# A change to a kernel

A Trainium2 kernel in raw Bass. Each change is traced through the code before it is run; then its result is given, and at the end why.

## The inputs

The reference program's inputs, by name, type and shape:

~~~text
x: float32 [16, 100, 128]
ctx_1024: float32 [16, 1444, 128]
mask_BxSxS2_ik0: int32 [16, 100, 1444]
mask_Bx1x1xS2_ik0: int32 [16, 1, 1, 1444]
L0_xattn_W: float32 [128, 128]
L0_xattn_b: float32 [128]
L0_ffn_routers: float32 [4, 128, 16]
L0_ffn_W1: float32 [16, 128, 512]
L0_ffn_W2: float32 [16, 512, 128]
L1_xattn_wq: float32 [128, 128]
L1_xattn_bq: float32 [128]
L1_xattn_wk: float32 [128, 128]
L1_xattn_bk: float32 [128]
L1_xattn_wv: float32 [128, 128]
L1_xattn_bv: float32 [128]
L1_xattn_wo: float32 [128, 128]
L1_xattn_bo: float32 [128]
L1_ffn_W_r: float32 [128, 128]
L1_ffn_W_k: float32 [128, 128]
L1_ffn_W_v: float32 [128, 128]
L1_ffn_mu_r: float32 [128]
L1_ffn_mu_k: float32 [128]
L2_xattn_wq: float32 [128, 128]
L2_xattn_bq: float32 [128]
L2_xattn_wk: float32 [128, 128]
L2_xattn_bk: float32 [128]
L2_xattn_wv: float32 [128, 128]
L2_xattn_bv: float32 [128]
L2_xattn_wo: float32 [128, 128]
L2_xattn_bo: float32 [128]
L2_ffn_router_w: float32 [128, 64]
L2_ffn_router_b: float32 [64]
L2_ffn_w1: float32 [64, 128, 32]
L2_ffn_b1: float32 [64, 32]
L2_ffn_w2: float32 [64, 32, 128]
L2_ffn_b2: float32 [64, 128]
L2_ffn_sw1: float32 [2, 128, 256]
L2_ffn_sb1: float32 [2, 256]
L2_ffn_sw2: float32 [2, 256, 128]
L2_ffn_sb2: float32 [2, 128]
L3_xattn_Wq: float32 [128, 128]
L3_xattn_bq: float32 [128]
L3_xattn_Wkv: float32 [128, 256]
L3_xattn_bkv: float32 [256]
L3_xattn_Wproj: float32 [128, 128]
L3_xattn_bproj: float32 [128]
L3_xattn_gq: float32 [8]
L3_xattn_gk: float32 [8]
L3_ffn_Wg: float32 [128, 8]
L3_ffn_W1: float32 [8, 128, 512]
L3_ffn_b1: float32 [8, 512]
L3_ffn_W2: float32 [8, 512, 128]
L3_ffn_b2: float32 [8, 128]
~~~

## The kernel

This version passes the check below. Parts that the changes do not touch are left out, as marked.

~~~python
from contextlib import ExitStack
import concourse.bass as bass
from concourse import mybir
F32 = mybir.dt.float32
F32R = mybir.dt.float32r
I32 = mybir.dt.int32
U32 = mybir.dt.uint32
ALU = mybir.AluOpType
ACT = mybir.ActivationFunctionType
X = mybir.AxisListType.X
B, SQ, D = 16, 100, 128
SK = 1444
NT = B * SQ
KT = (SK + 127) // 128
KLAST = SK - 128 * (KT - 1)
H, HD = 16, 8
GH = 4
GROUPS = H // GH
GQ = GH * SQ
TG = 4
BG = B // TG
NTG = NT // TG
E0, FF, L0 = 16, 512, 4
FC = FF // 128
# ... lines 25 to 28 left out
E2, H2, K2 = 64, 32, 8
HC2 = E2 * H2 // 128
ES, HS2 = 2, 256
SC2 = ES * HS2 // 128
# ... lines 33 to 46 left out
    def done(self, ins):
        ins.then_inc(self.sem, 1)
        self.n += 1
        self.eng.wait_ge(self.sem, self.base + self.n)
# ... lines 51 to 62 left out
    def sb(self, name, shape, dtype=F32):
        return self.stack.enter_context(self.nc.sbuf_tensor(f"{self.tag}_{name}", shape, dtype))
    def ps(self, name, shape):
        return self.stack.enter_context(self.nc.psum_tensor(f"{self.tag}_{name}", shape, F32))
# ... lines 67 to 69 left out
    def sems(self, names):
        return [self.sem(n) for n in names.split()]
    def block(self):
        return self.stack.enter_context(self.nc.Block())
def setup(nc, k, ins):
    with Scope(nc, "setup") as c:
        x_in, filled, cut, made = c.sems("x_in filled cut made")
        block = c.block()
        @block.sync
        def _(sp):
            sp.dma_start(k.x[:, :, :], ins["x"].rearrange("b q d -> q b d")).then_inc(x_in, 16)
            sp.wait_ge(x_in, 16)
# ... lines 82 to 113 left out
        def _(dve):
            dve.wait_ge(made, 1)
            ch = Chain(dve, made)
            ch.n = 1
            ch.done(dve.tensor_reduce(k.groupmask[:, :], k.headmask[:, :].rearrange("p (g j) -> p j g", j=GH), X, ALU.add))
            ch.done(dve.tensor_reduce(k.first[:, :], k.inhead[:, :, :], X, ALU.add))
            ch.done(dve.tensor_scalar(k.negident[:, :], k.ident[0:H, 0:H], -1.0, None, ALU.mult))
def layernorm(nc, k, tag, rows_to=None, loads=None, fills=None):
    with Scope(nc, tag) as c:
        centred = c.sb("centred", [SQ, B, D])
        square = c.sb("square", [SQ, B, D]) if rows_to is None else rows_to
        total, mean, spread, var, std, inv = (c.sb(n, [SQ, B]) for n in "total mean spread var std inv".split())
        turned = c.ps("turned", [128, TG, 512])
        step, centred_ready, squared, var_ready, std_ready, xn_ready, turned_ready, copied = c.sems(
            "step centred squared var std xn turned copied")
        halves = [slice(h * B // 2, (h + 1) * B // 2) for h in range(2)]
        block = c.block()
        if loads is not None:
            @block.sync
            def _(sp):
                loads(sp)
        if fills is not None:
            @block.gpsimd
            def _(pool):
                fills(pool)
# ... lines 139 to 158 left out
        def _(pe):
            for g in range(TG):
                pe.wait_ge(xn_ready, g + 1)
                for j in range(BG):
                    last = pe.transpose(turned[:, g, j * SQ:(j + 1) * SQ], square[:, g * BG + j, :], k.ident[0:SQ, 0:SQ])
                last.then_inc(turned_ready, 1)
        @block.scalar
        def _(act):
            act.preload_act_table(ACT.Sqrt)
            for h, s in enumerate(halves):
                act.wait_ge(centred_ready, h + 1)
                act.activation(square[:, s, :], centred[:, s, :], ACT.Square).then_inc(squared, 1)
            for h, s in enumerate(halves):
                act.wait_ge(var_ready, h + 1)
                act.activation(std[:, s], var[:, s], ACT.Sqrt).then_inc(std_ready, 1)
            for g in range(TG):
                act.wait_ge(turned_ready, g + 1)
                act.copy(k.xnT[:, g * NTG:(g + 1) * NTG], turned[:, g, 0:NTG]).then_inc(copied, 1)
def l0_attention(nc, k, m, ins):
    with Scope(nc, "l0a") as c:
        w = c.sb("w", [128, D])
        bias = c.sb("b", [128, 1])
        (w_in,) = c.sems("w_in")
        def loads(sp):
# ... lines 183 to 191 left out
        logits = c.sb("logits", [SQ, 2, SK])
        probs = c.sb("probs", [SQ, 2, SK])
        probsT = c.sb("probsT", [128, 2, KT, SQ])
        negmax = c.sb("negmax", [SQ, 2])
        total = c.sb("total", [SQ, 2])
        inv = c.sb("inv", [SQ, 2])
        ps = c.ps("ps", [128, 2, 3 * 512])
        py = c.ps("py", [128, 2, 512])
# ... lines 200 to 204 left out
        q1_ready, scored, masked, maxed, exped, turned, kept, outed, added, step = c.sems(
            "q1_ready scored masked maxed exped turned kept outed added step")
        block = c.block()
# ... lines 208 to 350 left out
PAIRS = 2
PC = 2 * (HD + 1)
VC = GROUPS * PAIRS * PC
UNITS = KT * GROUPS
SPAN = 3
SLOTS = UNITS // SPAN
NP = 6
# ... lines 358 to 362 left out
class KeyMaker:
    ROUND = B // L0
    KU = 12
    HALF = KT // 2
    RING = 4
    def __init__(self, nc, o, store, ins):
        self.store, self.ins = store, ins
# ... lines 370 to 379 left out
        self.w_in, self.filled = o.sems("kw_in filled")
# ... lines 381 to 387 left out
    def loads(self, sp):
# ... lines 389 to 407 left out
    def values_act(self, act, b, t, bank):
# ... lines 409 to 412 left out
        at = (t % self.HALF) * VC
        act.copy(self.vst[:, half % 2, :, at:at + VC].rearrange("p n (h e) -> p n h e", e=HD + 1)[:, :, :, 0:HD],
                 bank[:, 0:3 * D].rearrange("p (n h e) -> p n h e", n=3, e=HD)).then_inc(self.v_kept, 1)
    def values_sp(self, sp, b):
        for part in range(2):
            half = 2 * b + part
            sp.wait_ge(self.v_kept, b * KT + (part + 1) * self.HALF)
            at = part * self.HALF * VC
# ... lines 421 to 447 left out
    def keys_act(self, act, b, banks):
# ... lines 449 to 454 left out
        def keep(layer, ci, x):
# ... lines 456 to 459 left out
            act.activation(self.made[:, self.place(b, layer), a:a + m], banks[self.BANK[x]][:, 0:m], ACT.Identity,
                           bias=self.cols[:, layer - 1:layer]).then_inc(self.k_kept, 1)
# ... lines 462 to 513 left out
    def keys_sp(self, sp, b):
        def out(layer):
# ... lines 516 to 519 left out
            at = self.place(b, layer)
# ... lines 521 to 529 left out
def heads_attention(nc, k, ins, layer, store):
    masked, normed = layer == 2, layer == 3
    with Scope(nc, f"a{layer}") as c:
# ... lines 533 to 541 left out
        w_in, wo_in, cols_in, cleared, stack_made = c.sems("w_in wo_in cols_in cleared stack_made")
# ... lines 543 to 555 left out
        def loads(sp):
# ... lines 557 to 571 left out
        def fills(pool):
# ... lines 573 to 576 left out
            for h in range(H):
                g, p, j = h // GH, h % GH // 2, h % 2
                at = 32 * g + (HD + 1) * j
# ... lines 580 to 590 left out
        probs = c.sb("probs", [128, NP, SPAN * GQ])
# ... lines 592 to 594 left out
        own = c.sb("own", [128, PAIRS, SQ])
# ... lines 596 to 622 left out
        bias_full, prod_ready, bound_full, flag_ready, parted = c.sems("bias_full prod_ready bound_full flag_ready parted")
        scored, exped, mixed, qstack_ready = c.sems("scored exped mixed qstack_ready")
        numer_free, own_ready, den_full, att_ready, y_full, added = c.sems(
            "numer_free own_ready den_full att_ready y_full added")
        counted, v_kept = c.sems("counted v_kept")
        max_full, max_free, turned, shift_ready, row_ready = c.sems("max_full max_free turned shift_ready row_ready")
        d_step, f_step, a_step, m_step = c.sems("d_step f_step a_step m_step")
        block = c.block()
# ... lines 631 to 633 left out
        def _(sp):
            for b in range(1, B):
                for half in range(2):
                    sp.wait_ge(k_low, 2 * b - 1 + half)
                    load_keys(sp, b, half)
                if b >= 2:
                    sp.wait_ge(mixed, (b - 1) * KT)
                    load_values(sp, b)
        @block.tensor
        def _(pe):
# ... lines 644 to 656 left out
            for n in range(TG * GROUPS):
                at, g = divmod(n, GROUPS)
# ... lines 659 to 664 left out
                to = score[:, (n % 6) * 512:(n % 6) * 512 + NTG]
# ... lines 666 to 691 left out
            def maxima(b):
# ... lines 693 to 698 left out
                for h in range(H):
                    pe.wait_ge(max_free, b * H + h + 1)
                    g = h // GH
                    for a, m in KCHUNKS:
                        at = (h % 2) * 1536 + a
# ... lines 704 to 713 left out
            def scores(b, s, shifted):
# ... lines 715 to 717 left out
                for i in range(SPAN):
                    t, g = divmod(s * SPAN + i, GROUPS)
                    to = slot_ps[:, n % 2, i, 0:GQ]
# ... lines 721 to 771 left out
        def _(act):
# ... lines 773 to 792 left out
            for n in range(0, TG * GROUPS, 2):
                at, g = divmod(n, GROUPS)
# ... lines 795 to 807 left out
        def _(dve):
# ... lines 809 to 853 left out
            for n in range(1, TG * GROUPS, 2):
                at, g = divmod(n, GROUPS)
                dve.wait_ge(stacked, n + 1)
                dve.tensor_copy(qrep[:, g, at * BG:(at + 1) * BG, :],
                                score[:, (n % 6) * 512:(n % 6) * 512 + NTG].rearrange("p (b q) -> p b q", q=SQ)).then_inc(rep_dve, 1)
            for half in range(2):
                dve.wait_ge(k_high, half + 1)
                low = kstack[64:128, 0, half * KHALF:(half + 1) * KHALF]
                dve.tensor_tensor(low, kraw[64:128, half, :], low.bitcast(F32), ALU.subtract).then_inc(k_low, 1)
# ... lines 863 to 872 left out
            def low_keys(b, half):
                dve.wait_ge(k_high, 2 * b + half + 1)
                low = kstack[64:128, b % 2, half * KHALF:(half + 1) * KHALF]
                dve.tensor_tensor(low, kraw[64:128, half, :], low.bitcast(F32), ALU.subtract).then_inc(k_low, 1)
# ... lines 877 to 887 left out
            def mask_values(b):
                dve.wait_ge(v_in[b % 2], 16 * (b // 2) + 16)
                dve.tensor_tensor(v[:, b % 2, :, :], v[:, b % 2, :, :],
                                  keep[:, b, :].unsqueeze(2).to_broadcast([128, KT, VC]), ALU.mult).then_inc(v_kept, 1)
            def maxima(b):
                if b:
                    dve.wait_ge(scored, b * SLOTS)
                if masked:
                    dve.tensor_copy(batchrow[:, :], k.ident[0:B, b:b + 1].to_broadcast([B, GQ])).then_inc(row_ready, 1)
# ... lines 897 to 900 left out
                dve.wait_ge(turned, b + 1)
                dve.tensor_tensor(shift[:, :, :], misc[0:H, 0:SQ].unsqueeze(1).to_broadcast([H, H, SQ]),
                                  k.negident[:, :].unsqueeze(2).to_broadcast([H, H, SQ]), ALU.mult).then_inc(shift_ready, 1)
            def batches(shifted):
# ... lines 905 to 917 left out
                if shifted:
                    dve.sem_inc(max_free, 2)
                dve.wait_ge(bias_full, 1)
                fin.done(dve.tensor_tensor(bo[:, :], bo[:, :], misc[0:SQ, 0:D], ALU.add))
                fin.done(dve.tensor_tensor(k.x[:, :, :], k.x[:, :, :], bo[:, :].unsqueeze(1).to_broadcast([SQ, B, D]), ALU.add))
                dve.sem_inc(biased, 1)
                for b in range(B + 1):
# ... lines 925 to 928 left out
                    if b:
                        dve.wait_ge(mixed, b * KT)
                        fin.done(dve.tensor_scalar(own[:, :, :], numer_[:, :, 0, :], k.first[:, 0:1], None, ALU.mult))
                        dve.scalar_tensor_tensor(own[:, :, :], numer_[:, :, 1, :], k.first[:, 1:2], own[:, :, :],
                                                 ALU.mult, ALU.add).then_inc(own_ready, 1)
                        dve.wait_ge(own_ready, b)
                        dve.sem_inc(numer_free, 1)
                    if b + 1 < B:
                        high_keys(b + 1, 0)
                    if b:
                        dve.wait_ge(den_full, b)
                        fin.done(dve.reciprocal(rden[:, :, :], misc[:, 0:PAIRS * SQ].rearrange("r (p q) -> r p q", p=PAIRS)))
                        dve.tensor_tensor(att[:, :, :], own[:, :, :], rden[:, :, :], ALU.mult).then_inc(att_ready, 1)
# ... lines 942 to 944 left out
                    if b:
                        dve.wait_ge(y_full, b)
                        dve.tensor_tensor(k.x[:, b - 1, :], k.x[:, b - 1, :], misc[0:SQ, 256:256 + D], ALU.add).then_inc(added, 1)
# ... lines 948 to 951 left out
                dve.wait_ge(added, B)
            dve.wait_ge(numer_free, 1)
            dve.wait_ge(flag_ready, 1)
            dve.sem_inc(parted, 1)
# ... lines 956 to 960 left out
def softmax_rows(dve, act_done, ch, logits, top, e, total, inv, probs, exp_ready, exped, E):
    wide = lambda a: a.unsqueeze(2).to_broadcast([SQ, B, E])
    ch.done(dve.tensor_reduce(top[:, :], logits[:, :, :], X, ALU.max))
    dve.tensor_tensor(e[:, :, :], logits[:, :, :], wide(top[:, :]), ALU.subtract).then_inc(exp_ready, 1)
    dve.wait_ge(exped, act_done)
    ch.done(dve.tensor_reduce(total[:, :], e[:, :, :], X, ALU.add))
    ch.done(dve.reciprocal(inv[:, :], total[:, :]))
    ch.done(dve.tensor_tensor(probs[:, :, :], e[:, :, :], wide(inv[:, :]), ALU.mult))
def first_largest(dve, ch, k, values, top, hit, onehot, E):
    wide = lambda a: a.unsqueeze(2).to_broadcast([SQ, B, E])
    back = k.backwards[0:SQ, 0:E].unsqueeze(1).to_broadcast([SQ, B, E])
    ch.done(dve.tensor_reduce(top[:, :], values[:, :, :], X, ALU.max))
    ch.done(dve.tensor_tensor(hit[:, :, :], values[:, :, :], wide(top[:, :]), ALU.is_equal))
    ch.done(dve.tensor_tensor(hit[:, :, :], hit[:, :, :], back, ALU.mult))
    best = k.best
    ch.done(dve.tensor_reduce(best[:, :], hit[:, :, :], X, ALU.max))
    ch.done(dve.tensor_tensor(onehot[:, :, :], wide(best[:, :]), back, ALU.is_equal))
def l1_ffn(nc, k, ins):
    with Scope(nc, "f1") as c:
        w = c.sb("w", [128, 3, D])
        mu = c.sb("mu", [128, 4])
        (w_in,) = c.sems("w_in")
        def loads(sp):
            for n, name in enumerate(("W_rT", "W_kT", "W_vT")):
                sp.dma_start(w[:, n, :], ins[name]).then_inc(w_in, 16)
            sp.dma_start(mu[:, 0:1], ins["mu_r"]).then_inc(w_in, 16)
            sp.dma_start(mu[:, 1:2], ins["mu_k"]).then_inc(w_in, 16)
        layernorm(nc, k, "ln1f", loads=loads)
        xr = c.sb("xr", [128, B, SQ])
        xk = c.sb("xk", [128, B, SQ])
        act_k = c.sb("act_k", [128, NT])
        sq_k = c.sb("sq_k", [128, NT])
        gate = c.sb("gate", [SQ, B, D])
        part = c.sb("part", [SQ, B, D])
        ps = c.ps("ps", [128, TG, 512])
        pv = c.ps("pv", [128, TG, 512])
        k_full, relued, squared, r_full, gated, v_full, step = c.sems(
            "k_full relued squared r_full gated v_full step")
        block = c.block()
        @block.vector
        def _(dve):
            ch = Chain(dve, step)
            xn = k.xnT[:, :].rearrange("p (b q) -> p b q", q=SQ)
            dve.wait_ge(w_in, 80)
            ch.done(dve.tensor_scalar(mu[:, 2:4], mu[:, 0:2], -1.0, 1.0, ALU.mult, ALU.add))
            for n, t in ((1, xk), (0, xr)):
                ch.done(dve.tensor_scalar(t[:, :, :], xn, mu[:, n:n + 1], None, ALU.mult))
                ch.done(dve.scalar_tensor_tensor(t[:, :, 1:SQ], xn[:, :, 0:SQ - 1], mu[:, 2 + n:3 + n],
                                                 t[:, :, 1:SQ], ALU.mult, ALU.add))
            for g in range(TG):
                dve.wait_ge(relued, g + 1)
                dve.tensor_tensor(sq_k[:, g * NTG:(g + 1) * NTG], act_k[:, g * NTG:(g + 1) * NTG],
                                  act_k[:, g * NTG:(g + 1) * NTG], ALU.mult).then_inc(squared, 1)
            for g in range(TG):
                dve.wait_ge(v_full, g + 1)
                dve.wait_ge(gated, g + 1)
                s = slice(g * BG, (g + 1) * BG)
                ch.done(dve.tensor_tensor(part[:, s, :], gate[:, s, :],
                                          pv[0:SQ, g, :].rearrange("q (b d) -> q b d", d=D), ALU.mult))
                ch.done(dve.tensor_tensor(k.x[:, s, :], k.x[:, s, :], part[:, s, :], ALU.add))
        @block.tensor
        def _(pe):
            pe.wait_ge(step, 3)
            for g in range(TG):
                pe.matmul(ps[:, g, 0:NTG], w[:, 1, :], xk[:, g * BG:(g + 1) * BG, :],
                          start=True, stop=True).then_inc(k_full, 1)
            pe.wait_ge(step, 5)
            for g in range(TG):
                pe.wait_ge(relued, g + 1)
                for j in range(BG):
                    last = pe.matmul(ps[0:SQ, g, j * D:(j + 1) * D], xr[:, g * BG + j, :], w[:, 0, :],
                                     start=True, stop=True)
                last.then_inc(r_full, 1)
            for g in range(TG):
                pe.wait_ge(squared, g + 1)
                for j in range(BG):
                    b = g * BG + j
                    last = pe.matmul(pv[0:SQ, g, j * D:(j + 1) * D], sq_k[:, b * SQ:(b + 1) * SQ], w[:, 2, :],
                                     start=True, stop=True)
                last.then_inc(v_full, 1)
        @block.scalar
        def _(act):
            for g in range(TG):
                act.wait_ge(k_full, g + 1)
                act.activation(act_k[:, g * NTG:(g + 1) * NTG], ps[:, g, 0:NTG], ACT.Relu).then_inc(relued, 1)
            for g in range(TG):
                act.wait_ge(r_full, g + 1)
# ... lines 1048 to 1209 stand in the diff
        self.w2 = o.sb("w2", [128, 2, FC, D])
        self.b1 = o.sb("b1", [128, 2, FC])
        self.loaded = o.sems("w_in0 w_in1")
        self.ins = ins
    def load(self, sp, e, j):
        ins = self.ins
        sp.dma_start(self.w1[:, j, :], ins["L3_W1"][e]).then_inc(self.loaded[j], 16)
        sp.dma_start(self.w2[:, j, :, :], ins["L3_W2"][e].rearrange("(c p) d -> p c d", p=128)).then_inc(self.loaded[j], 16)
        sp.dma_start(self.b1[:, j, :], ins["L3_b1"][e]).then_inc(self.loaded[j], 16)
def all_experts(nc, k, experts, E, func, gates, acc):
    with Scope(nc, "f3d") as c:
        w1, w2, b1, w_in = experts.w1, experts.w2, experts.b1, experts.loaded
        own = c.sb("own", [SQ, 2, B])
        hidden = c.sb("hidden", [128, 2, FC, NTG])
        ph = c.ps("ph", [128, 4, 512])
        py = c.ps("py", [128, 2, 512])
        h_full, h_ready, y_full, y_added, own_ready, step = c.sems(
            "h_full h_ready y_full y_added own_ready step")
        block = c.block()
        HALVES = E // 2
        @block.sync
        def _(sp):
            with sp.Fori(1, HALVES) as i:
                for j in range(2):
                    sp.wait_ge(y_full, TG * (2 * i + j) - TG + 2)
                    experts.load(sp, 2 * i + j, j)
        W_IN = 48
        @block.tensor
        def _(pe):
            def up(e, i, j, g):
                s = TG * e + g
                if g == 0:
                    pe.wait_ge(w_in[j], W_IN * i + W_IN)
                for ci in range(FC):
                    pe.wait_ge(h_ready, FC * s + ci + 1)
                    pe.matmul(ph[:, ci, 0:NTG], w1[:, j, ci * 128:(ci + 1) * 128], k.xnT[:, g * NTG:(g + 1) * NTG],
                              start=True, stop=True).then_inc(h_full, 1)
            def down(e, j, g, prev=0):
                s = TG * e + g - prev
                pe.wait_ge(h_ready, FC * s + 2 * FC)
                pe.wait_ge(y_added, s + 1)
                gg = (g - prev) % TG
                for jb in range(BG):
                    for ci in range(FC):
                        last = pe.matmul(py[0:SQ, gg % 2, jb * D:(jb + 1) * D], hidden[:, gg % 2, ci, jb * SQ:(jb + 1) * SQ],
                                         w2[:, j, ci, :], start=(ci == 0), stop=(ci == FC - 1))
                last.then_inc(y_full, 1)
            up(0, 0, 0, 0)
            for g in range(1, TG):
                up(0, 0, 0, g)
                down(0, 0, g, 1)
            up(1, 0, 1, 0)
            down(1, 0, 0, 1)
            for g in range(1, TG):
                up(1, 0, 1, g)
                down(1, 1, g, 1)
            with pe.Fori(1, HALVES) as i:
                for j in range(2):
                    for g in range(TG):
                        up(2 * i + j, i, j, g)
                        down(2 * i + j, j if g else 1 - j, g, 1)
            down(E, 1, 0, 1)
        @block.scalar
        def _(act):
            act.sem_inc(h_ready, FC)
            act.preload_act_table(func)
            def ups(e, i, j):
                act.wait_ge(w_in[j], W_IN * i + W_IN)
                for g in range(TG):
                    s = TG * e + g
                    act.wait_ge(y_full, s + 1)
                    for ci in range(FC):
                        act.wait_ge(h_full, FC * s + ci + 1)
                        act.activation(hidden[:, g % 2, ci, :], ph[:, ci, 0:NTG], func,
                                       bias=b1[:, j, ci:ci + 1]).then_inc(h_ready, 1)
            act.sem_inc(y_full, 2)
            with act.Fori(0, HALVES) as i:
# ... lines 1287 to 1289 left out
        def _(dve):
            dve.sem_inc(y_added, 2)
            def adds(e, j):
                dve.tensor_copy(own[:, j, :], gates[:, :, e]).then_inc(own_ready, 1)
                dve.wait_ge(own_ready, e + 1)
                for g in range(TG):
                    s = TG * e + g
                    dve.wait_ge(y_full, s + 3)
                    for jb in range(BG):
                        b = g * BG + jb
                        dve.scalar_tensor_tensor(acc[:, b, :], py[0:SQ, g % 2, jb * D:(jb + 1) * D], own[:, j, b:b + 1],
                                                 acc[:, b, :], ALU.mult, ALU.add).then_inc(step, 1)
                    dve.wait_ge(step, s * BG + BG)
                    dve.sem_inc(y_added, 1)
            with dve.Fori(0, HALVES) as i:
                adds(2 * i, 0)
                adds(2 * i + 1, 1)
def l0_round(nc, k, m, maker, ins, layer):
    rows_, router = m.rows, m.router
    with Scope(nc, f"f0r{layer}") as c:
# ... lines 1310 to 1315 left out
        earlier = c.sb("earlier", [SQ, E0, E0])
        first, end = c.sb("first", [SQ, E0]), c.sb("end", [SQ, E0])
# ... lines 1318 to 1322 left out
        top, best, total, gate = (c.sb(n, [SQ, B]) for n in "top best total gate".split())
# ... lines 1324 to 1326 left out
        w1 = c.sb("w1", [128, 2, FF])
        hidden = c.sb("hidden", [128, 2, FC, 128])
        ph = c.ps("ph", [128, 2, 512])
        py = c.ps("py", [128, 2, 512])
        pt = c.ps("pt", [128, 2, 512])
        pr = c.ps("pr", [128, 2, 512])
        (routed, exp_ready, exped, scanned, counted, slot_ready, expert_ready, sorted_, turned, xsT_ready,
# ... lines 1334 to 1337 left out
        block = c.block()
        xs_in = c.sems(" ".join(f"xs_in{i}" for i in range(BLOCKS // GB)))
        fetched = c.sems(" ".join(f"fetched{g}" for g in range(TG)))
        more = layer < L0 - 1
# ... lines 1342 to 1358 left out
        def choose(ch, dve, s, scores):
            n = s.stop - s.start
            wide = lambda a: a.unsqueeze(2).to_broadcast([SQ, n, E0])
            back = k.backwards[0:SQ, 0:E0].unsqueeze(1).to_broadcast([SQ, n, E0])
            ch.done(dve.tensor_reduce(top[:, s], scores, X, ALU.max))
            ch.done(dve.tensor_tensor(hit[:, s, :], scores, wide(top[:, s]), ALU.is_equal))
            ch.done(dve.tensor_tensor(hit[:, s, :], hit[:, s, :], back, ALU.mult))
            ch.done(dve.tensor_reduce(best[:, s], hit[:, s, :], X, ALU.max))
            ch.done(dve.tensor_tensor(m.onehot[:, :, s].rearrange("q e b -> q b e"), wide(best[:, s]), back, ALU.is_equal))
            ch.done(dve.tensor_tensor(m.shifted[:, s, :], scores, wide(top[:, s]), ALU.subtract))
        @block.sync
        def _(sp):
            if layer == 0:
                for e in range(E0):
                    sp.dma_start(m.w1[:, e, :], ins["L0_W1"][e]).then_inc(m.up_in, 16)
# ... lines 1374 to 1385 left out
        def _(pool):
            if layer == 0:
                for e in range(E0):
                    pool.dma_start(m.w2[:, e, :, :], ins["L0_W2"][e].rearrange("(c p) d -> p c d", p=128)).then_inc(m.weights_in, 16)
            pool.wait_ge(slot_ready, 1)
            if layer == 0:
                pool.wait_ge(m.cleared, 16 * -(-BLOCKS * 128 // NT))
# ... lines 1393 to 1409 left out
        def _(pe):
# ... lines 1411 to 1459 left out
            def up(s, j):
                pe.wait_ge(w1_ready, s + 1)
                pe.wait_ge(silued, s + 1)
                pe.wait_ge(xsT_ready, s // GB + 1)
                for ci in range(FC):
                    last = pe.matmul(ph[:, j, ci * 128:(ci + 1) * 128], w1[:, j, ci * 128:(ci + 1) * 128],
                                     xsT[:, s // GB % 2, s % GB, :], start=True, stop=True)
                last.then_inc(up_full, 1)
            def down(s, j):
                pe.wait_ge(silued, s + 1 + C)
                pe.wait_ge(ys_ready, s + 1)
                pe.sem_inc(parted, 1)
                ex = pe.value_load(expert[0:1, s:s + 1] if isinstance(s, int) else expert[0:1, bass.ds(s, 1)],
                                   min_val=0, max_val=E0 - 1)
                for ci in range(FC):
                    last = pe.matmul(py[:, j, 0:D], hidden[:, j, ci, :], m.w2[:, bass.ds(ex, 1), ci, :],
                                     start=(ci == 0), stop=(ci == FC - 1))
                last.then_inc(down_full, 1)
            def group(i, head, tail):
                for n in range(GB):
                    s = i * GB + n
                    up(s, n % 2)
                    if not (head and n == 0):
                        down(s - 1, (n - 1) % 2)
                    if s < len(late) * KT:
                        values_between(s)
                    if n == 1 and not tail:
                        turn(i + 1)
                if tail:
                    down(BLOCKS - 1, (BLOCKS - 1) % 2)
            def turn(i):
                pe.wait_ge(xs_in[i], 16)
                if i >= 2:
                    pe.wait_ge(xsT_ready, i - 1)
                for n in range(GB):
                    last = pe.transpose(pt[:, i % 2, n * 128:(n + 1) * 128], xs[:, i * GB + n, :], k.ident[:, :])
                last.then_inc(turned, 1)
# ... lines 1497 to 1511 left out
            def route(g):
                pe.wait_ge(copied, g + 1)
                routes(pe, g, pt[:, g % 2, :], NTG)
# ... lines 1515 to 1523 left out
        def _(act):
# ... lines 1525 to 1538 left out
            def group(i, head, tail):
                for n in range(GB):
                    s = i * GB + n
                    act.wait_ge(up_full, s + 2)
                    act.wait_ge(down_full, s + 1)
                    act.activation(hidden[:, n % 2, :, :], ph[:, n % 2, :].rearrange("p (c q) -> p c q", q=128),
                                   ACT.Silu).then_inc(silued, 1)
                    if s < len(late) * KT:
                        maker.values_act(act, late[s // KT], s % KT, spare[s % 2])
# ... lines 1548 to 1559 left out
        def _(dve):
# ... lines 1561 to 1594 left out
            def weigh(s, j):
                ex = dve.value_load(expert[0:1, s:s + 1] if isinstance(s, int) else expert[0:1, bass.ds(s, 1)],
                                    min_val=0, max_val=E0 - 1)
                dve.tensor_copy(w1[:, j, :], m.w1[:, bass.ds(ex, 1), :]).then_inc(w1_ready, 1)
# ... lines 1599 to 1603 left out
            def group(i, head, tail):
# ... lines 1605 to 1626 left out
            def scale(g):
                s = slice(g * BG, (g + 1) * BG)
                dve.wait_ge(fetched[g], 16 * BG)
                by = gate[:, s].unsqueeze(2).to_broadcast([SQ, BG, D])
                dve.tensor_tensor(rows_[:, s, :], rows_[:, s, :], by, ALU.mult).then_inc(scaled, 1)
                if not more:
                    dve.wait_ge(scaled, g + 1)
                    ch.done(dve.tensor_tensor(k.x[:, s, :], k.x[:, s, :], rows_[:, s, :], ALU.add))
            maker.keys_dve(dve, late[0], banks)
            def pick(g):
                dve.wait_ge(routed_next, g + 1)
                choose(ch, dve, slice(g * BG, (g + 1) * BG),
                       pt[0:SQ, g % 2, NTG:NTG + BG * E0].rearrange("q (b e) -> q b e", e=E0))
                dve.sem_inc(picked, 1)
# ... lines 1641 to 1658 left out
        self.w1 = o.sb("w1", [128, E0, FF])
        self.w2 = o.sb("w2", [128, E0, FC, D])
        self.rows = o.sb("rows", [SQ, B, D])
        self.router = o.sb("router", [128, L0, E0])
# ... lines 1663 to 1671 left out
def l3_ffn(nc, k, ins):
    with Scope(nc, "f3") as o:
        gates = o.sb("gates", [SQ, B, E3])
        experts = Experts(o, ins)
        with Scope(nc, "f3r") as c:
            wg = c.sb("wg", [128, E3])
            b2 = c.sb("b2", [E3, D])
            (r_in,) = c.sems("r_in")
            def loads(sp):
# ... lines 1681 to 1685 left out
            logits, e, probs, hit, one1, one2, rest, pos, before, keep, left = (
# ... lines 1687 to 1689 left out
            top, total, inv, g1, g2, den = (c.sb(n, [SQ, B]) for n in "top total inv g1 g2 den".split())
            gatesT = c.sb("gatesT", [E3, NT])
            ps = c.ps("ps", [128, 512])
            pc = c.ps("pc", [128, 512])
            pt = c.ps("pt", [128, TG, 512])
            routed, exp_ready, exped, ones_ready, counted, gated, turned, turned_in, b2_full, step = c.sems(
# ... lines 1696 to 1721 left out
            def _(act):
                act.preload_act_table(ACT.Exp)
                act.wait_ge(exp_ready, 1)
                act.activation(e[:, :, :], e[:, :, :], ACT.Exp).then_inc(exped, 1)
                act.wait_ge(turned, 1)
                act.copy(gatesT[:, :].rearrange("e (g t) -> e g t", g=TG), pt[0:E3, :, 0:NTG]).then_inc(turned_in, 1)
            @block.vector
            def _(dve):
                ch = Chain(dve, step)
                wide = lambda a: a.unsqueeze(2).to_broadcast([SQ, B, E3])
# ... lines 1732 to 1774 left out
        block = c.block()
        @block.sync
        def _(sp):
            sp.dma_start(out.rearrange("b q d -> q b d"), k.x[:, :, :]).then_inc(stored, 16)
            sp.wait_ge(stored, 16)
# ... lines 1780 to 1785 left out
        k.xnT = c.sb("xnT", [128, NT])
        k.ident = c.sb("ident", [128, 128])
# ... lines 1788 to 1792 left out
        k.ones = c.sb("ones", [128, 128])
# ... lines 1794 to 1797 left out
        k.first = c.sb("first", [128, 2])
# ... lines 1799 to 1836 left out
    for n, (q, kk, v, o, turn) in {
        1: ("L1_xattn_wq", "L1_xattn_wk", "L1_xattn_wv", "L1_xattn_wo", False),
        2: ("L2_xattn_wq", "L2_xattn_wk", "L2_xattn_wv", "L2_xattn_wo", True),
    }.items():
# ... lines 1841 to 1858 left out
    ins = {n: nc.dram_tensor(f"in_{n}", a.shape, mybir.dt.from_np(a.dtype), kind="ExternalInput").ap()
           for n, a in arrays.items()}
# ... lines 1861 to 1864 left out
~~~

## The check

Each version is built for the chip and then run in the instruction-level simulator with its race detector on. The run must end, and the outputs must be finite and agree with the reference within bounds. A version can fail by a data race, a semaphore race, a deadlock, NaN or inf, wrong values, a read of memory that it has not written, or a refusal by the build. The simulator fills memory that was never written with NaN and refuses most reads of bytes that still belong to an earlier tile.

## Change 1, to the kernel above

~~~diff
--- before.py
+++ after.py
@@ -1048,162 +1048,242 @@
                 act.activation(gate[:, g * BG:(g + 1) * BG, :], ps[0:SQ, g, :].rearrange("q (b d) -> q b d", d=D),
                                ACT.Sigmoid).then_inc(gated, 1)
 def l2_ffn(nc, k, ins):
+    CH = HC2 + SC2
+    ORDER = tuple(range(HC2, CH)) + tuple(range(HC2))
     with Scope(nc, "f2") as c:
         router = c.sb("router", [128, E2])
         router_b = c.sb("router_b", [SQ, E2])
-        w1 = c.sb("w1", [128, (HC2 + SC2) * 128])
-        b1 = c.sb("b1", [128, HC2 + SC2])
-        w2 = c.sb("w2", [128, HC2 + SC2, D])
+        w1 = c.sb("w1", [128, CH * 128])
+        b1 = c.sb("b1", [128, CH])
+        w2 = c.sb("w2", [128, CH, D])
         b2 = c.sb("b2", [2 * E2, D])
         picked = c.sb("picked", [E2, HC2, 128])
         picker = c.sb("picker", [2 * E2, HC2, 128], F32R)
         sb2 = c.sb("sb2", [ES, D])
-        (w_in,) = c.sems("w_in")
+        w_in, r_in, cut, picker_in = c.sems("w_in r_in cut picker_in")
         def loads(sp):
-            for t, name in ((router[:, :], "router_w"), (w1[:, 0:HC2 * 128], "w1"), (w1[:, HC2 * 128:], "sw1"),
+            sp.dma_start(router[:, :], ins["router_w"]).then_inc(r_in, 16)
+            sp.dma_start(router_b[:, :], ins["router_b"].partition_broadcast(SQ)).then_inc(r_in, 16)
+            for t, name in ((w1[:, 0:HC2 * 128], "w1"), (w1[:, HC2 * 128:], "sw1"),
                             (b1[:, 0:HC2], "b1"), (b1[:, HC2:], "sb1"), (w2[:, 0:HC2, :], "w2"),
                             (w2[:, HC2:, :], "sw2"), (b2[:, :], "b2"), (sb2[:, :], "sb2")):
                 sp.dma_start(t, ins[name]).then_inc(w_in, 16)
-            sp.dma_start(router_b[:, :], ins["router_b"].partition_broadcast(SQ)).then_inc(w_in, 16)
-        layernorm(nc, k, "ln2f", loads=loads)
-        logits, e, probs, left, chosen = (c.sb(n, [SQ, B, E2]) for n in "logits e probs left chosen".split())
-        weights = c.sb("weights", [SQ, B, 2, E2])
-        top, total, inv = (c.sb(n, [SQ, B]) for n in "top total inv".split())
-        best8 = c.sb("best8", [SQ, B, K2])
-        weightsT = c.sb("weightsT", [2 * E2, NT])
-        own = c.sb("own", [2 * E2, BG, SQ], F32R)
-        hidden = c.sb("hidden", [128, HC2 + SC2, NTG])
-        ph = c.ps("ph", [128, 3, 512])
-        pw = c.ps("pw", [128, 3, 512])
-        py = c.ps("py", [128, 2, 512])
-        (routed, exp_ready, exped, top_done, weighted, turned, weightsT_ready, own_ready,
-         h_full, h_free, w_full, h_ready, scaled, y_full, y_added, step, cut, picker_in) = c.sems(
-            "routed exp_ready exped top_done weighted turned weightsT own_ready h_full h_free w_full "
-            "h_ready scaled y_full y_added step cut picker_in")
-        block = c.block()
-        CH = HC2 + SC2
-        @block.sync
-        def _(sp):
-            sp.wait_ge(cut, 3)
-            for part in range(2):
-                sp.dma_start(picker[part * E2:(part + 1) * E2, :, :].bitcast(F32), picked[:, :, :]).then_inc(picker_in, 16)
-        @block.gpsimd
-        def _(pool):
+        def fills(pool):
             band = picked[:, :, :].rearrange("e c (j f) -> e (c j) f", f=H2)
             pool.memset(picked[:, :, :], 1.0).then_inc(cut, 1)
             for n, sign in enumerate((-1, 1)):
                 pool.wait_ge(cut, n + 1)
                 pool.affine_select(out=band, in_=band, pattern=[[sign, E2], [0, H2]], base=0, channel_multiplier=-sign,
                                    compare_op=ALU.is_ge, fill=0.0).then_inc(cut, 1)
+            pool.wait_ge(cut, 3)
+            for part in range(2):
+                pool.dma_start(picker[part * E2:(part + 1) * E2, :, :].bitcast(F32), picked[:, :, :]).then_inc(picker_in, 16)
+        layernorm(nc, k, "ln2f", loads=loads, fills=fills)
+        e = c.sb("e", [SQ, B, E2])
+        probs, left, chosen = (c.sb(n, [SQ, BG, E2]) for n in "probs left chosen".split())
+        weights = c.sb("weights", [SQ, BG, 2, E2])
+        top, total, inv = (c.sb(n, [SQ, BG]) for n in "top total inv".split())
+        best8 = c.sb("best8", [SQ, BG, K2])
+        own = c.sb("own", [2 * E2, 2, BG, SQ], F32R)
+        hidden = c.sb("hidden", [128, 2, CH, NTG])
+        yT = c.sb("yT", [128, 2, NTG])
+        sbcol = c.sb("sbcol", [128, 2])
+        ph = c.ps("ph", [128, 3, 512])
+        pw = c.ps("pw", [128, 2, 512])
+        py = c.ps("py", [128, 2, 512])
+        pt = c.ps("pt", [128, 512])
+        routed, logits_kept, exp_ready, exped, top_done, weighted, turned, own_ready = c.sems(
+            "routed logits_kept exp_ready exped top_done weighted turned own_ready")
+        up_full, h_ready, w_full, scaled, y_full, y_kept, back_full, added, step, bias_full, bias_kept = c.sems(
+            "up_full h_ready w_full scaled y_full y_kept back_full added step bias_full bias_kept")
+        block = c.block()
+        @block.tensor
+        def _(pe):
+            def route(g):
+                if g >= 2:
+                    pe.wait_ge(logits_kept, g - 1)
+                for j in range(BG):
+                    b = g * BG + j
+                    at = (g % 2) * BG * E2 + j * E2
+                    last = pe.matmul(py[0:SQ, 1, at:at + E2], k.xnT[:, b * SQ:(b + 1) * SQ], router[:, :], start=True, stop=True)
+                last.then_inc(routed, 1)
+            def up(g, s):
+                n = g * CH + s
+                if n >= 3:
+                    pe.wait_ge(h_ready, n - 2)
+                ci = ORDER[s]
+                pe.matmul(ph[:, n % 3, 0:NTG], w1[:, ci * 128:(ci + 1) * 128], k.xnT[:, g * NTG:(g + 1) * NTG],
+                          start=True, stop=True).then_inc(up_full, 1)
+            def turn(g):
+                pe.wait_ge(weighted, g + 1)
+                if g == 0:
+                    pe.wait_ge(bias_kept, 1)
+                if g >= 2:
+                    pe.wait_ge(added, g - 1)
+                for j in range(BG):
+                    last = pe.transpose(pt[:, j * SQ:(j + 1) * SQ], weights[:, j, :, :].rearrange("q n e -> q (n e)"),
+                                        k.ident[0:SQ, 0:SQ])
+                last.then_inc(turned, 1)
+            def pick(g, ci):
+                n = g * HC2 + ci
+                if n >= 2:
+                    pe.wait_ge(scaled, n - 1)
+                if ci == 0:
+                    pe.wait_ge(own_ready, g + 1)
+                pe.matmul(pw[:, n % 2, 0:NTG], picker[:, ci, :], own[:, g % 2, :, :], start=True, stop=True).then_inc(w_full, 1)
+            def down(g, s):
+                ci = ORDER[s]
+                if s == 0 and g >= 2:
+                    pe.wait_ge(y_kept, g - 1)
+                if s == 0 and g == 1:
+                    pe.wait_ge(logits_kept, TG)
+                if s < SC2:
+                    pe.wait_ge(h_ready, g * CH + s + 1)
+                else:
+                    pe.wait_ge(scaled, g * HC2 + ci + 1)
+                pe.matmul(py[:, g % 2, 0:NTG], w2[:, ci, :], hidden[:, g % 2, s, :], start=(s == 0), stop=False)
+            def back(g):
+                pe.wait_ge(y_kept, g + 1)
+                pe.wait_ge(own_ready, min(g + 2, TG))
+                if g:
+                    pe.wait_ge(added, g)
+                for j in range(BG):
+                    last = pe.transpose(pt[0:SQ, j * D:(j + 1) * D], yT[:, g % 2, j * SQ:(j + 1) * SQ], k.ident[:, :])
+                last.then_inc(back_full, 1)
+            pe.wait_ge(r_in, 32)
+            route(0)
+            pe.wait_ge(w_in, 128)
+            for s in range(CH):
+                up(0, s)
+                if s in (3, 7, 11):
+                    route((s + 1) // 4)
+                if s == 12:
+                    pe.matmul(pt[:, 0:2], sb2[:, :], k.ones[0:ES, 0:2], start=True, stop=True).then_inc(bias_full, 1)
+                if s == 13:
+                    turn(0)
+            pe.wait_ge(picker_in, 32)
+            for g in range(TG):
+                for s in range(CH):
+                    if g + 1 < TG:
+                        up(g + 1, s)
+                    if 2 <= s < CH - 2:
+                        pick(g, s - 2)
+                    down(g, s)
+                    if s == 3 and g:
+                        back(g - 1)
+                    if s == 15 and g + 1 < TG:
+                        turn(g + 1)
+                pe.matmul(py[:, g % 2, 0:NTG], b2[:, :], own[:, g % 2, :, :].bitcast(F32), start=False, stop=True).then_inc(y_full, 1)
+            back(TG - 1)
+        @block.scalar
+        def _(act):
+            def silu(g, s):
+                n = g * CH + s
+                ci = ORDER[s]
+                act.wait_ge(up_full, n + 1)
+                act.activation(hidden[:, g % 2, s, :], ph[:, n % 3, 0:NTG], ACT.Silu, bias=b1[:, ci:ci + 1]).then_inc(h_ready, 1)
+            def keep_weights(g):
+                act.wait_ge(turned, g + 1)
+                act.copy(own[:, g % 2, :, :], pt[:, 0:NTG].rearrange("e (b q) -> e b q", q=SQ)).then_inc(own_ready, 1)
+            def keep_outputs(g):
+                act.wait_ge(y_full, g + 1)
+                act.activation(yT[:, g % 2, :], py[:, g % 2, 0:NTG], ACT.Identity, bias=sbcol[:, 0:1]).then_inc(y_kept, 1)
+            act.preload_act_table(ACT.Exp)
+            act.wait_ge(exp_ready, 1)
+            act.activation(e[:, 0:BG, :], e[:, 0:BG, :], ACT.Exp).then_inc(exped, 1)
+            act.preload_act_table(ACT.Silu)
+            for s in range(CH):
+                silu(0, s)
+                if s == 12:
+                    act.wait_ge(bias_full, 1)
+                    act.copy(sbcol[:, :], pt[:, 0:2]).then_inc(bias_kept, 1)
+                if s == 15:
+                    keep_weights(0)
+            act.preload_act_table(ACT.Exp)
+            act.wait_ge(exp_ready, TG)
+            act.activation(e[:, BG:, :], e[:, BG:, :], ACT.Exp).then_inc(exped, 1)
+            act.preload_act_table(ACT.Silu)
+            act.wait_ge(bias_kept, 1)
+            for g in range(TG):
+                for s in range(CH):
+                    if g + 1 < TG:
+                        silu(g + 1, s)
+                    if s == 1 and g:
+                        keep_outputs(g - 1)
+                    if s == 15 and g + 1 < TG:
+                        keep_weights(g + 1)
+            keep_outputs(TG - 1)
         @block.vector
         def _(dve):
             ch = Chain(dve, step)
-            dve.wait_ge(w_in, 160)
-            dve.wait_ge(routed, 1)
-            ch.done(dve.tensor_tensor(logits[:, :, :], py[0:SQ, 0:2, :].rearrange("q g (b e) -> q (g b) e", e=E2),
-                                      router_b[:, :].unsqueeze(1).to_broadcast([SQ, B, E2]), ALU.add))
-            softmax_rows(dve, 1, ch, logits, top, e, total, inv, probs, exp_ready, exped, E2)
-            for b in range(B):
-                dve.max(best8[:, b, :], probs[:, b, :]).then_inc(top_done, 1)
-            for b in range(B):
-                dve.wait_ge(top_done, b + 1)
-                last = dve.match_replace(left[:, b, :], best8[:, b, :], probs[:, b, :], -1.0)
-                last.then_inc(top_done, 1)
-            dve.wait_ge(top_done, 2 * B)
-            ch.done(dve.tensor_scalar(chosen[:, :, :], left[:, :, :], -1.0, None, ALU.is_equal))
-            ch.done(dve.tensor_tensor(chosen[:, :, :], chosen[:, :, :], probs[:, :, :], ALU.mult))
-            ch.done(dve.tensor_reduce(total[:, :], best8[:, :, :], X, ALU.add))
-            ch.done(dve.reciprocal(inv[:, :], total[:, :]))
-            ch.done(dve.tensor_tensor(left[:, :, :], chosen[:, :, :], inv[:, :].unsqueeze(2).to_broadcast([SQ, B, E2]),
-                                      ALU.mult))
-            ch.done(dve.tensor_copy(weights[:, :, 0, :].bitcast(F32R), left[:, :, :]))
-            dve.tensor_tensor(weights[:, :, 1, :].bitcast(F32R), left[:, :, :], weights[:, :, 0, :],
-                              ALU.subtract).then_inc(weighted, 1)
-            dve.wait_ge(weightsT_ready, TG)
-            def group(g, first):
-                if not first:
-                    dve.wait_ge(y_full, g)
-                dve.tensor_copy(own[:, :, :], weightsT[:, :].rearrange("e (g b q) -> e g b q", g=TG, q=SQ)[:, g, :, :])\
-                    .then_inc(own_ready, 1)
+            wide = lambda a: a.unsqueeze(2).to_broadcast([SQ, BG, E2])
+            def logits(g):
+                s = slice(g * BG, (g + 1) * BG)
+                at = (g % 2) * BG * E2
+                dve.wait_ge(routed, g + 1)
+                dve.tensor_tensor(e[:, s, :], py[0:SQ, 1, at:at + BG * E2].rearrange("q (b e) -> q b e", e=E2),
+                                  router_b[:, :].unsqueeze(1).to_broadcast([SQ, BG, E2]), ALU.add).then_inc(logits_kept, 1)
+                dve.wait_ge(logits_kept, g + 1)
+                ch.done(dve.tensor_reduce(top[:, :], e[:, s, :], X, ALU.max))
+                dve.tensor_tensor(e[:, s, :], e[:, s, :], wide(top[:, :]), ALU.subtract).then_inc(exp_ready, 1)
+                dve.wait_ge(exp_ready, g + 1)
+            def softmax(g):
+                s = slice(g * BG, (g + 1) * BG)
+                dve.wait_ge(exped, 1 if g == 0 else 2)
+                ch.done(dve.tensor_reduce(total[:, :], e[:, s, :], X, ALU.add))
+                ch.done(dve.reciprocal(inv[:, :], total[:, :]))
+                ch.done(dve.tensor_tensor(probs[:, :, :], e[:, s, :], wide(inv[:, :]), ALU.mult))
+                for j in range(BG):
+                    dve.max(best8[:, j, :], probs[:, j, :]).then_inc(top_done, 1)
+            def choose(g):
+                dve.wait_ge(top_done, (2 * g + 1) * BG)
+                for j in range(BG):
+                    dve.match_replace(left[:, j, :], best8[:, j, :], probs[:, j, :], -1.0).then_inc(top_done, 1)
+                dve.wait_ge(top_done, (2 * g + 2) * BG)
+                ch.done(dve.tensor_scalar(chosen[:, :, :], left[:, :, :], -1.0, None, ALU.is_equal))
+                ch.done(dve.tensor_tensor(chosen[:, :, :], chosen[:, :, :], probs[:, :, :], ALU.mult))
+            def weigh(g):
+                ch.done(dve.tensor_reduce(total[:, :], best8[:, :, :], X, ALU.add))
+                ch.done(dve.reciprocal(inv[:, :], total[:, :]))
+                ch.done(dve.tensor_tensor(left[:, :, :], chosen[:, :, :], wide(inv[:, :]), ALU.mult))
+                if g:
+                    dve.wait_ge(turned, g)
+                ch.done(dve.tensor_copy(weights[:, :, 0, :].bitcast(F32R), left[:, :, :]))
+                dve.tensor_tensor(weights[:, :, 1, :].bitcast(F32R), left[:, :, :], weights[:, :, 0, :],
+                                  ALU.subtract).then_inc(weighted, 1)
+                dve.wait_ge(weighted, g + 1)
+            def scale(g, ci):
+                n = g * HC2 + ci
+                dve.wait_ge(w_full, n + 1)
+                dve.wait_ge(h_ready, g * CH + SC2 + ci + 1)
+                dve.tensor_tensor(hidden[:, g % 2, SC2 + ci, :], hidden[:, g % 2, SC2 + ci, :], pw[:, n % 2, 0:NTG],
+                                  ALU.mult).then_inc(scaled, 1)
+            def add(g):
+                s = slice(g * BG, (g + 1) * BG)
+                dve.wait_ge(back_full, g + 1)
+                dve.tensor_tensor(k.x[:, s, :], k.x[:, s, :], pt[0:SQ, :].rearrange("q (b d) -> q b d", d=D),
+                                  ALU.add).then_inc(added, 1)
+            dve.wait_ge(r_in, 32)
+            logits(0)
+            softmax(0)
+            choose(0)
+            weigh(0)
+            for g in range(1, TG):
+                logits(g)
+            for g in range(TG):
+                more = g + 1 < TG
                 for ci in range(HC2):
-                    dve.wait_ge(w_full, g * HC2 + ci + 1)
-                    dve.wait_ge(h_ready, g * CH + ci + 1)
-                    dve.tensor_tensor(hidden[:, ci, :], hidden[:, ci, :], pw[:, ci % 3, 0:NTG], ALU.mult).then_inc(scaled, 1)
-                dve.wait_ge(y_full, g + 1)
-                dve.tensor_tensor(k.x[:, :, :].rearrange("q (g b) d -> q g b d", b=BG)[:, g, :, :],
-                                  k.x[:, :, :].rearrange("q (g b) d -> q g b d", b=BG)[:, g, :, :],
-                                  py[0:SQ, 0, :].rearrange("q (b d) -> q b d", d=D), ALU.add).then_inc(y_added, 1)
-            group(0, True)
-            with dve.Fori(1, TG) as g:
-                group(g, False)
-        @block.scalar
-        def _(act):
-            act.preload_act_table(ACT.Exp)
-            act.wait_ge(exp_ready, 1)
-            act.activation(e[:, :, :], e[:, :, :], ACT.Exp).then_inc(exped, 1)
-            act.sem_inc(h_free, 3)
-            def group(g):
-                for ci in range(CH):
-                    act.wait_ge(h_full, g * CH + ci + 1)
-                    if ci == 0:
-                        act.wait_ge(y_full, g) if not isinstance(g, int) or g > 0 else None
-                    act.activation(hidden[:, ci, :], ph[:, ci % 3, 0:NTG], ACT.Silu, bias=b1[:, ci:ci + 1]).then_inc(h_ready, 1)
-                    act.wait_ge(h_ready, g * CH + ci + 1)
-                    act.sem_inc(h_free, 1)
-            group(0)
-            for g in range(TG):
-                act.wait_ge(turned, g + 1)
-                act.copy(weightsT[:, g * NTG:(g + 1) * NTG], pw[:, g % 2, 0:NTG]).then_inc(weightsT_ready, 1)
-            with act.Fori(1, TG) as g:
-                group(g)
-        @block.tensor
-        def _(pe):
-            pe.wait_ge(w_in, 160)
-            for b in range(B):
-                last = pe.matmul(py[0:SQ, b // 8, (b % 8) * E2:(b % 8 + 1) * E2], k.xnT[:, b * SQ:(b + 1) * SQ],
-                                 router[:, :], start=True, stop=True)
-            last.then_inc(routed, 1)
-            xg = k.xnT[:, :].rearrange("p (g t) -> p g t", g=TG)
-            def up(g, ci):
-                pe.wait_ge(h_free, g * CH + ci + 1)
-                pe.matmul(ph[:, ci % 3, 0:NTG], w1[:, ci * 128:(ci + 1) * 128], xg[:, g, :],
-                          start=True, stop=True).then_inc(h_full, 1)
-            for ci in range(CH):
-                up(0, ci)
-            pe.wait_ge(weighted, 1)
-            for g in range(TG):
-                if g >= 2:
-                    pe.wait_ge(weightsT_ready, g - 1)
-                for j in range(BG):
-                    last = pe.transpose(pw[:, g % 2, j * SQ:(j + 1) * SQ],
-                                        weights[:, g * BG + j, :, :].rearrange("q n e -> q (n e)"), k.ident[0:SQ, 0:SQ])
-                last.then_inc(turned, 1)
-            pe.wait_ge(weightsT_ready, TG)
-            pe.wait_ge(picker_in, 32)
-            def group(g):
-                pe.wait_ge(own_ready, g + 1)
-                for ci in range(CH):
-                    if not isinstance(g, int):
-                        up(g, ci)
-                    if ci < HC2:
-                        if ci >= 3 or not isinstance(g, int):
-                            pe.wait_ge(scaled, g * HC2 + ci - 2 if ci >= 3 else g * HC2)
-                        pe.matmul(pw[:, ci % 3, 0:NTG], picker[:, ci, :], own[:, :, :],
-                                  start=True, stop=True).then_inc(w_full, 1)
-                pe.wait_ge(scaled, g * HC2 + HC2)
-                pe.wait_ge(h_ready, g * CH + CH)
-                if not isinstance(g, int):
-                    pe.wait_ge(y_added, g)
-                for j in range(BG):
-                    to = py[0:SQ, 0, j * D:(j + 1) * D]
-                    for ci in range(CH):
-                        pe.matmul(to, hidden[:, ci, j * SQ:(j + 1) * SQ], w2[:, ci, :], start=(ci == 0), stop=False)
-                    pe.matmul(to, own[:, j, :].bitcast(F32), b2[:, :], start=False, stop=False)
-                    last = pe.matmul(to, k.ones[0:ES, 0:SQ], sb2[:, :], start=False, stop=True)
-                last.then_inc(y_full, 1)
-            group(0)
-            with pe.Fori(1, TG) as g:
-                group(g)
+                    scale(g, ci)
+                    if ci == 1 and more:
+                        softmax(g + 1)
+                    if ci == 3 and g:
+                        add(g - 1)
+                    if ci == 5 and more:
+                        choose(g + 1)
+                    if ci == 8 and more:
+                        weigh(g + 1)
+            add(TG - 1)
+            dve.wait_ge(added, TG)
 class Experts:
     def __init__(self, o, ins):
         self.w1 = o.sb("w1", [128, 2, FF])
~~~

### Trace

1. The hunks, in order.
 - Constants: `CH = HC2 + SC2` = 16+4 = 20; `ORDER` = 16..19, then 0..15.
 - Loads: router and router_b move to `r_in` (2×16 = 32); eight other loads on `w_in` (w1, sw1, b1, sb1, w2, sw2, b2, sb2 = 128).
 - Picker construction moves to `fills(pool)` inside layernorm; its DMAs move to the Pool queue.
 - Buffers: `e` stays [SQ,B,E2]; the others shrink to a group; `own`, `hidden`, `yT` get two slots. PSUM: ph 3, pw 2, py 2, pt 1 = 8 banks.
 - Tensor, scalar and vector programs are rewritten without Fori.

2. Space. PSUM: 3+2+2+1 = 8 banks of 2 KiB, exactly full; layernorm's `turned` (4 banks) belongs to its own Scope, closed earlier. SBUF per partition: hidden 2·20·400·4 = 64000, against 32000; own 3200, yT 3200. Removed: probs, left, chosen shrink from 4096 to 1024 each and logits (4096) goes; weights 8192 to 2048; weightsT (6400) goes. Removed: 4096+3·3072+6144+6400 = 25856. Added: 32000+1600+3200 = 36800. Net is about +11 KB. f2 holds w1 10240, w2 10240, picker and picked 16384, e 4096, hidden 64000: about 120 KB with the rest, plus k.x 8192, xnT 6400 and small constants. That fits the 208 KiB the Trainium skill gives, unless unseen persistent buffers are large.

3. Fills. Does the ordering hold? `memset` gives cut=1; n=0 waits 1, gives 2; n=1 waits 2, gives 3; then wait 3 and two DMAs give `picker_in` 32. The destination is bitcast to F32 as before, so no cast arises. The names `cut`, `picker_in` live in scope c, outside layernorm. Layernorm takes `fills=`, already in its printed signature. Layernorm also names semaphores "step centred ..."; its Scope tag is `ln2f`, distinct from `f2`. The block may end before the `w_in` DMAs land; PE waits `picker_in` 32 and `w_in` 128. Closed.

4. Load waits. PE waits r_in 32 before `route(0)`, then w_in 128 before `up`. DVE waits r_in 32 before reading router_b. Act reads b1 after `up_full`, which PE raises after w_in 128: ordered. xnT was written in layernorm's block; a Block end separates them, as in f1.

5. Routing on py bank 1. `route(g)` writes 4·64 = 256 columns at 0 or 256. g=0 and g=1 share bank 1. At s=3 PE runs `route(1)` with no wait on DVE's read of columns 0:256 in `logits(0)`. Does DVE read bank 1 while PE writes it? DVE's `logits(0)` waits routed 1 and reads py[0:SQ,1,0:256]. PE after route(0) waits w_in 128, then up(0,0..3), where up(0,3) waits `h_ready` ≥ 1 (n-2 = 1). h_ready 1 comes from silu(0,0), which on Act sits after `act.wait_ge(exp_ready, 1)`. exp_ready 1 comes from DVE after `logits_kept` ≥ 1. So PE's route(1), after up(0,3), is ordered after logits(0)'s read through h_ready. That closes it.
 `route(2)` at s=7: waits logits_kept 1, writes columns 0:256 of bank 1. DVE's `logits(1)` reads columns 256:512 after routed 2, at whatever time: DVE does softmax(0), choose(0), weigh(0) and then logits(1). Is route(2) ordered with logits(1)'s read? PE at s=7: up(0,7) waits h_ready ≥ 5. Act's silu(0,s) needs only up_full and, for s=12, bias_full. Nothing there depends on logits(1). `pe.wait_ge(logits_kept, g - 1)` for g=2 is 1, satisfied by logits(0). So route(2) can write bank 1 while DVE reads the other half of it. Is it a collision? The Trainium skill's PSUM page says two engines in one bank × quadrant at once raise PSUM_COLLISION, including at disjoint columns.

6. Is it real in time? DVE between exped and logits(1): reduce [4×64], reciprocal, multiply, 4 max, 4 match_replace, two elementwise, then weigh's six: about 20 ops. PE meanwhile: up(0,4..7), then route(2), gated by silus of about 0.5 µs each. Act after exped runs table load and silu 0 onward. DVE's read waits routed 2 and weigh(0) complete; no order either way. Likewise route(3) at s=11 waits only logits_kept 2, writing columns 256:512, while DVE's logits(2) may read columns 0:256. Here logits_kept 2 lets DVE run logits(2) soon after, since logits(2) needs routed 3, already raised at s=7. So DVE's logits(2) read and PE's route(3) write are also unordered.

7. Does the checker count a same-bank, disjoint-column overlap? The check's option names bank conflicts among races. Whether it reports by vector clock or by actual overlap in time is not printed. The passing code offers a comparison: in the old version `pw` and `ph` rotated whole banks, and py's routing was read only after all 16 matmuls, so the old code never shared a bank in this way. In l1_ffn, `ps[0:SQ,g]` is used whole-bank per group after `relued`.

8. Has-written effects: route matmuls use start=True, which clears bits, not data, over bank 1; nothing accumulates there then. down(1,0) waits logits_kept 4 before starting accumulation in bank 1. Within a down group, bank g%2 sees start at s==0 and no other start. Values are fine. Also down(0,·) uses bank 0, disjoint from routing.

9. pt bank. bias matmul at s=12; Act copies, bias_kept; turn(0) waits bias_kept and weighted 1. Act's keep_weights(0) waits turned 1, then own_ready. turn(1) at g=0,s=15: last pt reader is keep_weights(0); PE passed pick(0,0) with own_ready 1, closed. back(0) at g=1,s=3 waits own_ready 2. turn(2) at g=1,s=15 waits added 1; back(1) waits own_ready 3 and added 1. back(3): min(5,4)=4, added 3. All ordered.

10. Deadlock. up(0,14) needs h_ready 12, and silu(0,12) precedes the bias wait; up(0,15) needs 13, raised before the bias copy. turn(0) waits weighted 1, which DVE reaches without PE beyond routing. Act's `exp_ready, TG` needs logits(3), which needs routed 4, raised at s=11. up(0,19) needs h_ready 17: silu(0,16) follows keep_weights(0), which needs turn(0) at s=13. No cycle. In the main loop, DVE scale(g,ci) needs w_full n+1 from pick at s=ci+2; down(g,s) at s=4+ci waits scaled ci+1, after pick. pick n waits scaled n-1. add(g-1) after scale(g,3) needs back(g-1) at s=3; PE gets there without scale 3, and y_kept from Act follows silu(g+1,1). weigh(g+1) waits turned g+1... in call terms `turned, g+1`, long raised; turn(g+1) at s=15 needs weighted from after scale(g,8), picked at s=10. No cycle.

11. hidden slots: silu(g+1,s) overwrites slot (g+1)%2 read by down(g-1,s). Act waits only up_full n+1; PE issues up(g+1,s) after down(g-1,19) in order, and matmuls complete in program order. That orders Act's write. own slot: keep_weights(2) overwrites slot 0 after turned 3, after PE's group 0 reads. yT slot 0: keep_outputs(2) waits y_full 3, after back(0). Scale's h_ready: `g*CH+SC2+ci+1`, matching s=4+ci. sbcol: Act's own wait on bias_kept. DVE's pt read in add versus turn(g+1): added waits hold.

12. DVE side: left, chosen, probs reuse across groups: choose(g+1) overwrites left after weights subtract was waited (weighted). best8 max(g+1) after weigh done. `dve.max` reuse of top_done: 8 per group, (2g+1)·4 and (2g+2)·4 agree. softmax's e reads follow exped 1 in group 0 and exped 2 in the later groups. Closed.

13. Ranking. Everything but routing closes. Forecast: the sharing of py bank 1 by `route(2)`/`route(3)` and the pending logits read is the fault met first, as a PSUM bank conflict; it is unordered rather than certain in time, and a detector keyed to addresses alone could let it pass.

Verdict before the run: it fails with a data race (chance of passing: 42 in 100).

### Result

The version failed with a data race.

~~~text
PsumBankConflict: PSUM bank conflict (core 0): PE WRITE(f2_py) and the earlier DVE READ(f2_py) both use PSUM bank 6, partitions 0-31, and nothing orders them: the earlier instruction is DVE instruction #1119 and engine PE is only synchronized with DVE instructions through #1100.
Prior Instruction I-36809 : DVE TensorTensor wait:S[f2_routed]>=2 out=[dt.float32@f2_e_set+256:[[1024, 100], [1, 256]]] in=[dt.float32@f2_py_set+768:[[1024, 100], [1, 256]], dt.float32@f2_router_b_set:[[64, 100], [0, 4], [1, 64]]] op=AluOpType.add  update:S[f2_logits_kept]++1
Current Instruction I-36076 :  PE Matmult wait:S[f2_logits_kept]>=1 out=[dt.float32@f2_py_set+512:[[1024, 100], [1, 64]]] in=[dt.float32@f2_router_set:[[64, 128], [1, 64]], dt.float32@k_xnT_set+800:[[1600, 128], [1, 100]]] start_tensor_calc=True stop_tensor_calc=True tile_size=(128, 128) tile_position=(0, 0) 
~~~

## Trying a fix

Step 5 found it. The PE write at `f2_py_set+512`, waiting `logits_kept>=1`, is `route(2)`; the DVE read at `+768`, waiting `routed>=2`, is `logits(1)`. Sharing bank 6, each route needs the previous read: `logits_kept` at g, which also covers step 6's `route(3)`.

~~~diff
--- before.py
+++ after.py
@@ -1101,6 +1101,6 @@
         def _(pe):
             def route(g):
-                if g >= 2:
-                    pe.wait_ge(logits_kept, g - 1)
+                if g:
+                    pe.wait_ge(logits_kept, g)
                 for j in range(BG):
                     b = g * BG + j
~~~

`logits(g - 1)` raises `logits_kept` to g, so every earlier read of the bank precedes `route(g)`. The stronger wait could deadlock, but `logits(g - 1)` needs only `routed` at g, raised by the previous route, and group 0's softmax needs only Act's first Exp. The next increment follows `route(g)`, so the count does not race. The remaining risk is a second fault in the pipelined `pt`, `own` or `hidden` slots, whose waits recount cleanly. Chance of passing: 88 in 100.

The patched version passed the check.

The pass confirms the cause. The patch cures the fault: `route(2)` and `route(3)` now wait for the previous group's read. `route(1)` was already ordered, so its wait is redundant. PE's work after `route(2)` can no longer run ahead of `weigh(0)` and `logits(1)`. Alternating the groups over both `py` banks would fit the old waits, with `down(0, 0)` then held for `logits_kept` 3; no run tested that. The patched version was not run on a chip.

## Why change 1 failed

The deciding rule is the message's: accesses by two engines to one PSUM bank on the same 32-partition quadrant need an order. Before the change all 16 routing matmuls preceded `routed`, and one DVE read followed it. The Trainium skill's page on PSUM states the hardware side: overlapping access to one bank and quadrant raises `PSUM_COLLISION`, disjoint columns included, and spoils reads. A chip run could be harmed whenever the two overlap; not run.

The trace in hindsight. The forecast before the first run was right. Step 5 decided it, and it rightly closed `route(1)` through `h_ready` 1. Its "for s=12, bias_full" is off by one, without effect on the verdict: Act waits `bias_full` after `silu(0, 12)`, as step 10 says, so that wait gates the silus from s = 13 on.

Step 6 is false in "weigh's six": `weigh(0)` issues five DVE operations, so the list is 3 + 4 + 4 + 2 + 5 = 18, which the message's #1100 and #1119 fit.

Step 7's "The check's option names bank conflicts among races" has no support in the printed check, which names data races and no such option. The step left open whether overlap in time is needed. The result settles that: "nothing orders them" is enough, and disjoint columns do not help.

The second pair in step 6, `route(3)` against `logits(2)`, was never reported by a run. By the code it was unordered too, and in the patched version `route(3)` waits `logits_kept` 3, which `logits(2)` raises.

To carry over. When a change lets two engines work in different columns of one PSUM bank, check each access of one engine against every pending access of the other in the same bank and 32-partition quadrant, because disjoint columns do not separate them. A wait on the last reader of the same columns is not by itself enough.
